# A change to a kernel

A Trainium2 kernel in raw Bass. Each change is traced through the code before it is run; then its result is given, and at the end why.

## The inputs

From the reference program:

~~~python
kernel_name = 'mk_xattn_ffn_d2_seqx_r8_d4d31c'
~~~

The reference program's inputs, by name, type and shape:

~~~text
x: float32 [16, 128, 128]
ctx_1024: float32 [16, 128, 128]
L0_xattn_Wq: float32 [128, 8]
L0_xattn_bq: float32 [8]
L0_xattn_Wout: float32 [128, 128]
L0_xattn_bout: float32 [128]
L0_ffn_fc1_A: float32 [32, 128, 64]
L0_ffn_fc1_B: float32 [32, 64, 512]
L0_ffn_fc2_A: float32 [32, 512, 64]
L0_ffn_fc2_B: float32 [32, 64, 128]
L0_ffn_fc1_logits: float32 [32]
L0_ffn_fc2_logits: float32 [32]
L1_xattn_Wq: float32 [128, 128]
L1_xattn_bq: float32 [128]
L1_xattn_Wk: float32 [128, 128]
L1_xattn_bk: float32 [128]
L1_xattn_Wv: float32 [128, 128]
L1_xattn_bv: float32 [128]
L1_xattn_Wo: float32 [128, 128]
L1_xattn_bo: float32 [128]
L1_ffn_w_r1: float32 [128, 32]
L1_ffn_b_r1: float32 [32]
L1_ffn_w_r2: float32 [32, 8]
L1_ffn_b_r2: float32 [8]
L1_ffn_w_h1: float32 [128, 32]
L1_ffn_b_h1: float32 [32]
L1_ffn_w_h2: float32 [32, 1]
L1_ffn_b_h2: float32 [1]
L1_ffn_expert_w1: float32 [8, 256, 64]
L1_ffn_expert_b1: float32 [8, 64]
L1_ffn_expert_w2: float32 [8, 64, 384]
L1_ffn_expert_b2: float32 [8, 384]
L1_ffn_w_s1: float32 [256, 64]
L1_ffn_b_s1: float32 [64]
L1_ffn_w_s2: float32 [64, 384]
L1_ffn_b_s2: float32 [384]
L1_ffn_shared_weight: float32 []
L1_ffn_w_f1: float32 [128, 256]
L1_ffn_b_f1: float32 [256]
L1_ffn_w_f2: float32 [256, 128]
L1_ffn_b_f2: float32 [128]
L1_ffn_integration_weight: float32 [128]
L1_ffn_mu: float32 [128]
~~~

## The kernel

This version passes the check below. Parts that the changes do not touch are left out, as marked.

~~~python
import numpy as np
import concourse.bass as bass
from concourse import mybir
from contextlib import ExitStack
B, S, D = 16, 128, 128
T = B * S
CH = 512
NCH = T // CH
BPC = CH // S
DH, HEADS = 8, 16
NF = S // 2 + 1
TOPK = int(2 * np.log(256))
PRIM, RANK, FF = 32, 64, 512
KC = PRIM * RANK // 128
FT = FF // 128
E, H, HT = 8, 64, 4
# ... lines 17 to 29 left out
PACK_B = [("ew1", 128, 2 * E * H), ("ws1", 128, 4 * H), ("wq", 128, D),
          ("wf1", 128, 2 * D), ("wh1", 128, 4 * 32), ("wh1f", 128, 32), ("bq", 128, 1),
          ("wr1", 128, 32), ("br1", 32, 1), ("wr2", 33, E), ("bh1", 128, 1),
          ("wh2", 128, 1), ("bh2", 128, 1), ("eb1", 128, HT), ("bs1", 128, 1), ("bf1", 128, 2),
          ("wf2", 128, 2 * D), ("bf2", 128, 1), ("iw", 128, 1), ("mu", 128, 1), ("sw", 128, 1),
          ("tile_expert", 128, HT), ("bias_expert", 128, 1), ("iota", 128, E), ("others", 128, 128),
          ("sel_e", 128, 3), ("bs2", 128, 3)]
PACK_C = [("ew2", 128, HT * 3 * D), ("ws2", 128, 3 * D), ("eb2", 128, 3 * D)]
# ... lines 38 to 43 left out
def build(nc, d_xtok, d_xT, d_ctxT, d_packA, d_packB, d_packC, d_a1, d_b1, d_a2, d_b2, d_out):
    F, BF, U32 = mybir.dt.float32, mybir.dt.bfloat16, mybir.dt.uint32
    FR = mybir.dt.float32r
# ... lines 47 to 52 left out
    with ctx:
        def sb(name, shape, dt=F):
            return ctx.enter_context(nc.sbuf_tensor(name, shape, dt))
        sems = {}
        def sem(name):
            if name not in sems:
                sems[name] = ctx.enter_context(nc.semaphore(name))
            return sems[name]
# ... lines 61 to 63 left out
        xT = sb("xT", [128, T])
        ctxT_at = (nc.sbuf_base + 31) // 32 * 32
        ctxT = sb("ctxT", [128, T])
# ... lines 67 to 70 left out
        a1_f = sb("a1", [128, KC * D])
        b2_at = (nc.sbuf_base + 31) // 32 * 32
        b2_f = sb("b2", [128, KC * D])
        a1 = a1_f[:, :].rearrange("p (k d) -> p k d", k=KC)
# ... lines 75 to 90 left out
        ps = ctx.enter_context(nc.psum_tensor("ps", [128, 8 * CH], F))
# ... lines 92 to 127 left out
        lrs = sb("lrs", [128, 2, BPC])
        zz_at = (nc.sbuf_base + 31) // 32 * 32
        zz = sb("zz", [128, 4 * CH])
        ztok = zz[:, 0:2 * CH].rearrange("p (a b d) -> p a b d", a=2, b=BPC)
        zT = zz[:, 2 * CH:4 * CH].rearrange("p (a n) -> p a n", a=2)
        hB = hB_f[:, :].rearrange("p (a f n) -> p a f n", a=2, f=FT)
        att = ring[:, 0:10 * CH].rearrange("p (w a n) -> p w a n", w=5, a=2)
        qT = att[:, 0]
        bqs = sb("bqs", [128, 1])
        bvo = sb("bvo", [128, 1])
        nmax = sb("nmax", [128, 2, BPC])
        nms = sb("nms", [128, 2, BPC])
        prob = att[:, 2].rearrange("p a (b k) -> p a b k", b=BPC)
        psum_ = sb("psum_", [128, 2, BPC])
        prec = sb("prec", [128, 2, BPC])
# ... lines 143 to 149 stand in the diff
        ident_h = nc.alloc_sbuf_tensor_at("ident_h", [128, 128], BF, offset=pA_at + 4 * (colA["sf"][1] // 8 * 8))
        rt = sb("rt", [128, 7, B])
        pq_2 = sb("pq", [128, 2, 2 * BPC])
        sq_2 = sb("sq", [128, 2, 2 * BPC])
        swc = sb("swc", [128, 8])
        cf2 = sb("cf2", [128, 2, B])
        minus_1 = sb("minus_1", [128, 2 * BPC])
        IDX0 = 14 * CH
        idx = ring[:, IDX0:IDX0 + T].bitcast(BF).rearrange("p (c a n) -> p c a n", c=NCH, a=2)
        m72 = xtok_f[:, 0:T // 2].bitcast(BF)
        cb = hB_f[:, :].rearrange("p (c a n) -> p c a n", c=NCH, a=2)
        bp_e = sb("bp_e", [128, 3 * D], BF)
# ... lines 162 to 164 left out
        brem = ctxT[:, 2 * CH:2 * CH + 6 * D]
# ... lines 166 to 168 left out
        vT = a1_f
        hid_f = sb("hid", [128, HT * CH])
        hid = hid_f[:, :].rearrange("p (f n) -> p f n", f=HT)
        hs = wz[:, 2 * CH:3 * CH]
        hsh = sb("hsh", [128, 2, CH], FR)
        hm = (wz[:, 0:2 * CH].rearrange("p (k n) -> p k n", k=2),
              ring[:, IDX0 + T:IDX0 + T + 2 * CH].rearrange("p (k n) -> p k n", k=2))
        hm_even_at = (nc.sbuf_base + 31) // 32 * 32
        hm_even = sb("hm_even", [128, 2, NT, CH], FR)
        packC = nc.alloc_sbuf_tensor_at("packC", [128, nC], F, offset=hm_even_at)[:, :]
        def C(name):
            r, at, n = colC[name]
            return packC[0:r, at:at + n]
        last_w = nc.alloc_sbuf_tensor_at("last_w", [128, 6 * CH], F, offset=hm_even_at)[:, :]\
            .rearrange("p (a k n) -> p a k n", a=2, k=3)
        hm_odd = nc.alloc_sbuf_tensor_at("hm_odd", [128, 2, NT, CH], FR, offset=ring_at)
        ew2_hi = sb("ew2_hi", [128, HT * 3 * D], FR)
# ... lines 186 to 191 stand in the diff
        w1x_hi = placed("w1x_hi", W1C, b2_at)
        w1x_lo = placed("w1x_lo", W1C, pB_at + 4 * colB["ew1"][1])
        x_hi, x_lo = (placed(n, CH, xtok_at + 4 * (2 + i) * CH) for i, n in enumerate(("x_hi", "x_lo")))
        wf1_hi = placed("wf1_hi", 2 * D, b2_at + 4 * (W1C + CH))
        wf1_lo = placed("wf1_lo", 2 * D, pA_at + 4 * (nA - 2 * D))
        wh1_hi = sb("wh1_hi", [128, 128], FR)[:, :]
        wh1_lo = placed("wh1_lo", 128, pB_at + 4 * colB["wh1"][1])
        wh2s = sb("wh2s", [128, 1], FR)
        xn_hi, xn_lo = placed("xn_hi", CH, ctxT_at + 4 * 3 * CH), placed("xn_lo", CH, zz_at + 4 * 2 * CH)
        h1s = placed("h1s", CH, kv_at + 4 * 7 * CH)
        v_hi, v_lo = placed("v_hi", CH, b2_at + 4 * W1C), placed("v_lo", CH, pA_at)
        bg = kv[:, 0:6 * CH].rearrange("p (a k n) -> p a k n", a=2, k=3)
        ne = kv[:, 6 * CH:7 * CH]
        th = kv[:, 7 * CH:8 * CH]
        al = ctxT[:, 0:3 * CH].rearrange("p (k n) -> p k n", k=3)
        fh = zz[:, 0:2 * CH].rearrange("p (f n) -> p f n", f=2)
        xn = zz[:, 2 * CH:3 * CH]
        h1 = zz[:, 3 * CH:4 * CH]
        rr = ctxT[:, 3 * CH:4 * CH]
        res = xT
        def ck(c):
            return slice(c * CH, (c + 1) * CH)
        ident = A("ident")
        block = ctx.enter_context(nc.Block())
        def hid_bank(s, j):
            if s <= 1:
                return bank[((2, 3), (7, 6))[s][order(s).index(j) % 2]]
            return bank[(6, 7)[j % 2]]
        def order(s):
# ... lines 221 to 228 stand in the diff
            return bank[2 + g % 2][:, 0:VB * VK].rearrange("p (b n) -> p b n", b=VB)
        STEPS = ITER * NCH
        ALPHA, BETA, GATE = 0, 1, 2
        def parts(s):
            return (BETA, GATE) if s < NCH else (BETA, ALPHA, GATE)
        def group(s, i):
            return 2 * s + i if s < NCH else 2 * NCH + 3 * (s - NCH) + i
        def group_of(s, part):
            return group(s, parts(s).index(part))
        def owner(n):
            s = next(r for r in range(STEPS) if n < group(r, len(parts(r))))
            return s, parts(s)[n - group(s, 0)]
        LAST = group(STEPS - 1, 2)
        def group_ps(n):
            at = (n + 1) % 2 * 3 * CH
            return ps[:, at:at + 3 * CH].rearrange("p (k n) -> p k n", k=3)
        HC = CH // 2
        def cut(i):
            return slice(i * HC, (i + 1) * HC)
        def refined(engine, n):
# ... lines 249 to 254 stand in the diff
            for which, c in (("att", t - 1), ("ffn", t + 2), ("rt", t - 2)):
                if 0 <= c < NCH:
                    LN[which, c] = len(LN)
        @block.sync
        def _(sp):
            for dst, src, name in ((pA[:, :], d_packA, "in_A"),
                                   (ctxT[:, 0:T // 2], d_ctxT[:, 0:T // 2], "in_ctx_0"),
                                   (ctxT[:, T // 2:T], d_ctxT[:, T // 2:T], "in_ctx_1"),
                                   (xtok[:, :, :], d_xtok, "in_xtok"), (xT[:, :], d_xT, "in_x"),
                                   (a1[:, :, :], d_a1, "in_a1")):
                sp.dma_start(dst, src).then_inc(sem(name), 16)
            for i in range(4):
                sp.dma_start(b1_piece(i), d_b1[:, i * KP:(i + 1) * KP, :]).then_inc(sem(f"in_b1_{i}"), 16)
            sp.dma_start(b2[:, :, :], d_b2).then_inc(sem("in_b2"), 16)
            for f in range(FT):
                if f:
                    sp.wait_ge(sem("w1_piece"), f)
# ... lines 272 to 277 stand in the diff
            for i in range(2):
                part = slice((NCH - 1) * CH + i * HC, (NCH - 1) * CH + (i + 1) * HC)
                sp.wait_ge(sem("res"), NCH + i)
                sp.dma_start(d_out[:, part], res[:, part]).then_inc(sem("out"), 16)
            sp.wait_ge(sem("out"), 16 * (NCH + 1))
        @block.gpsimd
        def _(pool):
            pool.memset(mhalf[:, :], -0.5).then_inc(sem("mhalf"), 1)
            pool.memset(ones[:, :], 1.0).then_inc(sem("ones"), 1)
            pool.memset(minus_1[:, :], -1.0).then_inc(sem("minus_1"), 1)
            pool.wait_ge(sem("mhalf"), 1)
            pool.wait_ge(sem("veps"), 1)
            pool.tensor_tensor(rstd[:, :], veps[:, :], mhalf[:, :], ALU.pow).then_inc(sem("rstd"), 1)
# ... lines 291 to 299 stand in the diff
            pooled = [0]
            def link(ins):
                pooled[0] += 1
                ins.then_inc(sem("pool_chain"), 1)
                pool.wait_ge(sem("pool_chain"), pooled[0])
            def weigh(c):
                t = slice(c * BPC, (c + 2) * BPC)
                pq, sq = pq_2[:, :, :], sq_2[:, :, :]
                pool.wait_ge(sem("de"), c // 2 + 1)
                pool.wait_ge(sem("first"), c // 2 + 1)
                link(pool.tensor_scalar(pq[:, 1, :], rt[:, 6, t], 1.0, None, ALU.add))
                link(pool.tensor_tensor(pq[:, 0, :], pq[:, 1, :], minus_1[:, :], ALU.pow))
                link(pool.tensor_tensor(pq[:, 1, :], rt[:, 6, t], pq[:, 0, :], ALU.mult))
                link(pool.tensor_scalar(pq, pq, swc[:, 4:5], None, ALU.mult))
                link(pool.tensor_tensor(sq, pq, rt[:, 5, t].unsqueeze(1).to_broadcast([128, 2, 2 * BPC]), ALU.mult))
                link(pool.tensor_tensor(pq, pq, sq, ALU.subtract))
                for k in range(2):
                    pool.tensor_tensor(cf2[:, k, t], sq[:, k, :], pq[:, 1 - k, :], ALU.add)\
                        .then_inc(sem("cf2"), 1)
                pool.wait_ge(sem("cf2"), c + 2)
# ... lines 320 to 329 stand in the diff
            for i, n in enumerate(("log1", "log2")):
                act.activation(lg_e[:, i, :], A(n), ACT.Exp, bias=lg_n[:, i:i + 1],
                               accum_out=lg_n[:, 2 + i:3 + i]).then_inc(sem("lge"), 1)
            act.wait_ge(sem("cw_ps"), 1)
            act.activation(cw[:, :, :], bank[1][0:NF, 0:2 * D].rearrange("p (a d) -> p a d", a=2),
                           ACT.Copy).then_inc(sem("cw"), 1)
            act.wait_ge(sem("wvo_ps"), 1)
            act.activation(A("wv"), bank[6][:, 0:D], ACT.Copy).then_inc(sem("wvo"), 1)
            for g in range(VG):
                b0, nb = g * VB, min(VB, B - g * VB)
                act.wait_ge(sem("v_ps"), g + 1)
                act.wait_ge(sem("k8"), g + 1)
                act.activation(vtok[:, b0:b0 + nb, :], vk_bank(g)[:, 0:nb, 0:D], ACT.Copy)\
                    .then_inc(sem("v"), 1)
            for c in range(NCH):
                act.wait_ge(sem("k_ps"), c + 1)
                act.activation(kT[:, ck(c)], bank[6 + c % 2][:, :], ACT.Identity, bias=A("bk"))\
# ... lines 347 to 349 left out
            act.wait_ge(sem("w1_ps"), 1)
            act.activation(w1[:, :], bank[6][:, :], ACT.Copy).then_inc(sem("w1"), 1)
            act.wait_ge(sem("y_ps"), 1)
            act.activation(yb[:, :], bank[4][:, 0:128], ACT.Identity, bias=A("bout")).then_inc(sem("yb"), 1)
            def ln_evac(which, c, dst):
                act.wait_ge(sem("zt_ps"), LN[which, c] + 1)
                act.activation(dst, bank[6][:, :], ACT.Copy).then_inc(sem("z"), 1)
# ... lines 357 to 371 left out
            def q_evac(c):
# ... lines 373 to 377 left out
                act.activation(qT[:, c % 2, :], bank[5][:, :], ACT.Identity, bias=bqs[:, 0:1], scale=SCALE)\
# ... lines 379 to 387 left out
            def r1_gelu(c):
# ... lines 389 to 391 left out
                act.activation(r1[0:32, c % 2, :], router_bank(c)[0:32, :], ACT.Gelu, bias=W("br1"))\
                    .then_inc(sem("r1"), 1)
            def second_exp(c):
                act.wait_ge(sem("dl"), c // 2 + 1)
                t = slice(c * BPC, (c + 2) * BPC)
                act.activation(rt[:, 6, t], rt[:, 4, t], ACT.Exp).then_inc(sem("de"), 1)
            def expand_evac(c, ba, bb):
                for k in range(2):
                    act.wait_ge(sem("idx_ps"), 2 * c + k + 1)
                    act.activation(idx[:, c, k, :], bank[(ba, bb)[k]][:, :], ACT.Copy)\
                        .then_inc(sem("idx"), 1)
            def weights_evac(c, ba, bb):
                for k in range(2):
                    act.wait_ge(sem("c_ps"), 2 * c + k + 1)
                    act.activation(cb[:, c, k, :], bank[(ba, bb)[k]][:, :], ACT.Copy).then_inc(sem("cb"), 1)
            def hidden_gelus(s, tiles=range(HT + 1)):
                for j in tiles:
                    act.wait_ge(sem("hid_ps"), 5 * s + order(s).index(j) + 1)
                    if j == HT:
                        if s >= 1:
                            act.wait_ge(sem("hsl"), s)
                        act.activation(hs, hid_bank(s, HT), ACT.Gelu, bias=W("bs1")).then_inc(sem("hs"), 1)
                        if s >= 2:
                            act.wait_ge(sem("part_ps"), group(s - 1, 0))
                        act.activation(hsh[:, s % 2, :], hid_bank(s, HT), ACT.Gelu, bias=W("bs1"))\
                            .then_inc(sem("hsu"), 1)
                    else:
                        if s >= 1:
                            act.wait_ge(sem("hm") if j else sem("hlo"), (HT - 1) * (s - 1) + j if j else hlo_at(s - 1, 0))
                        if s == 0 and j == order(0)[0]:
                            act.wait_ge(sem("bp"), 1)
                            act.wait_ge(sem("ew2_lo"), 2)
                        if j == 0:
                            if s >= 2:
                                act.wait_ge(sem("part_ps"), group(s - 1, 0))
                            act.activation(masked(s)[:, 0, 0, :], hid_bank(s, 0), ACT.Gelu,
# ... lines 428 to 433 left out
            act.activation(ew2_hi[:, :], C("ew2"), ACT.Copy).then_inc(sem("ew2_hi"), 1)
            act.activation(ws2_hi[:, :], C("ws2"), ACT.Copy).then_inc(sem("ew2_hi"), 1)
            act.wait_ge(sem("w2_ps"), 1)
            act.activation(w2[:, :, :], bank[7][:, :].rearrange("p (a d) -> p a d", a=FT), ACT.Copy)\
# ... lines 438 to 440 left out
            for t in range(NCH):
# ... lines 442 to 452 left out
                if t + 2 < NCH:
                    z_ffn(t + 2)
                if a:
                    exps(t - 1)
                if t == 1:
                    act.wait_ge(sem("in_B"), 16)
                    act.activation(swc[:, 0:1], W("sw"), ACT.Exp, scale=-1.0).then_inc(sem("swe"), 1)
                    act.activation(w1x_hi, pB[:, colB["ew1"][1]:colB["ew1"][1] + W1C], ACT.Copy)\
                        .then_inc(sem("w1x_hi"), 1)
                    act.activation(wf1_hi, W("wf1"), ACT.Copy).then_inc(sem("wf1_hi"), 1)
                    act.activation(wh1_hi, W("wh1"), ACT.Copy).then_inc(sem("wf1_hi"), 1)
                    act.activation(wh2s[:, :], W("wh2"), ACT.Copy).then_inc(sem("wf1_hi"), 1)
# ... lines 465 to 470 stand in the diff
            second_exp(0)
            expand_evac(0, 2, 3)
            hidden_gelus(0, (1, 2))
            ln_evac("rt", 2, xi[:, ck(2)])
            hidden_gelus(0, (0, 3))
            r1_gelu(2)
            hidden_gelus(0, (HT,))
            expand_evac(1, 3, 5)
            hidden_gelus(1, (1,))
            ln_evac("rt", 3, xi[:, ck(3)])
            hidden_gelus(1, (0,))
            r1_gelu(3)
            hidden_gelus(1, (2, 3, HT))
            def state_high(s):
                c = s % NCH
                act.wait_ge(sem("hid_ps"), 5 * s)
                if s >= NCH:
                    act.wait_ge(sem("xi"), c + 1)
                act.activation(x_hi, xi[:, ck(c)], ACT.Copy).then_inc(sem("xhi"), 1)
                if s >= NCH:
                    act.wait_ge(sem("v1"), c + 1)
                    act.activation(v_hi, vT[:, ck(c)], ACT.Copy).then_inc(sem("vhi"), 1)
# ... lines 493 to 506 left out
            def refine2(s):
# ... lines 508 to 510 left out
                act.activation(rr, bank[7], ACT.Identity, bias=bfi[:, 0:1], scale=iwh[:, 0:1])\
                    .then_inc(sem("rr"), 1)
                act.wait_ge(sem("h2_ps"), s + 1)
                act.activation(th, bank[6], ACT.Tanh, bias=bh2h[:, 0:1], scale=0.5)\
                    .then_inc(sem("th"), 1)
            def squashed(s, part):
# ... lines 517 to 519 left out
                if part == BETA:
                    if s >= NCH:
                        act.wait_ge(sem("xi"), s % NCH + 1)
                    else:
                        act.wait_ge(sem("z"), LN["rt", s] + 1)
                    act.activation(ne, xi[:, ck(s % NCH)], ACT.Identity, bias=W("mu"), scale=-1.0)\
                        .then_inc(sem("ne"), 1)
                act.wait_ge(sem("part_ps"), n + 1)
                out = (al, bg[:, 0], bg[:, 1])[part]
                f, scale, bias = (ACT.Softplus, 1.0, W("bs2", BETA, BETA + 1)) if part == BETA else \
                    (ACT.Tanh, 0.5, bs2h[:, part:part + 1])
                act.activation(out[:, 0], group_ps(n)[:, 0], f, scale=scale, bias=bias).then_inc(sem("squash"), 1)
                act.activation(out[:, 1:3], group_ps(n)[:, 1:3], f, scale=scale).then_inc(sem("squash"), 1)
            def last_gate():
                n = group_of(STEPS - 1, GATE)
                for k in range(2):
                    act.wait_ge(sem("stream_ps"), k + 1)
                    act.activation(bg[:, 1, k], group_ps(n)[:, k, :], ACT.Tanh, scale=0.5,
                                   bias=0.0 if k else bs2h[:, GATE:GATE + 1]).then_inc(sem("stream"), 1)
                act.wait_ge(sem("stream_ps"), 3)
                for i in range(2):
                    act.activation(bg[:, 1, 2, cut(i)], group_ps(n)[:, 2, cut(i)], ACT.Tanh, scale=0.5)\
# ... lines 542 to 552 left out
            def last_halt(i):
# ... lines 554 to 556 left out
                act.activation(th[:, cut(i)], bank[4 + i][:, 0:HC], ACT.Tanh, bias=bh2h[:, 0:1], scale=0.5)\
# ... lines 558 to 593 left out
        def _(dve):
# ... lines 595 to 600 left out
            for i, n in enumerate(("log1", "log2")):
# ... lines 602 to 622 left out
            for i in range(2):
                for half in range(2):
                    p = slice(64 * half, 64 * half + 64)
# ... lines 626 to 637 left out
            link(dve.tensor_tensor(qt[:, 1], qps, qt[:, 0], ALU.subtract))
# ... lines 639 to 646 left out
            for n, (i, j) in enumerate(((0, 0), (1, 1), (0, 1), (1, 0))):
                last = dve.tensor_tensor_reduce(out=junk[:, n, :], in0=fr[:, i, 0, :], in1=fr[:, j, 1, :],
                                                scale=1.0, scalar=0.0, op0=ALU.mult, op1=ALU.add,
# ... lines 650 to 654 left out
            dve.tensor_scalar(red[:, 5:6], red[:, 3:4], red[:, 2:3], A("a1"), ALU.subtract, ALU.mult)\
# ... lines 656 to 672 left out
            link(dve.tensor_tensor_reduce(out=ecor[:, 1, :], in0=ecor[:, 0, :], in1=junk[:, 4, :],
                                          scale=1.0, scalar=0.0, op0=ALU.mult, op1=ALU.add,
                                          accum_out=red[:, 7:8]))
            dve.reciprocal(red[:, 8:9], red[:, 7:8]).then_inc(sem("wspec"), 1)
            for n, name in enumerate(("cf", "sf")):
                dve.tensor_tensor_reduce(out=junk[:, n, :], in0=ecor[:, 1, :], in1=A(name),
                                         scale=1.0, scalar=0.0, op0=ALU.mult, op1=ALU.add,
# ... lines 680 to 689 left out
            dve.scalar_tensor_tensor(ab_f[:, 3, :], vs, wc, ab_f[:, 1, :], ALU.mult, ALU.subtract)\
# ... lines 691 to 696 left out
            for c in range(NCH):
                xv = xT[:, ck(c)].rearrange("p (b h c) -> p b h c", b=BPC, h=HEADS)
# ... lines 699 to 713 left out
            def ln_scale(which, c):
                n = LN[which, c]
                t = bank[n % 2]
                dve.wait_ge(sem("lrs"), n + 1)
                if n >= 2:
                    dve.wait_ge(sem("zt_ps"), n - 1)
                for j in range(BPC):
                    dve.tensor_scalar(ztok[:, n % 2, j, :], t[:, j * D:(j + 1) * D], lmv[:, n % 2, j, 0:1],
                                      lrs[:, n % 2, j:j + 1], ALU.subtract, ALU.mult)\
                        .then_inc(sem("ztok"), 1)
            def ffn_add(c):
                dve.wait_ge(sem("fo_ps"), c + 1)
                dve.tensor_tensor(xT[:, ck(c)], bank[4][:, :], xT[:, ck(c)], ALU.add)\
# ... lines 727 to 745 left out
            def att_add(c):
                dve.wait_ge(sem("o_ps"), c + 1)
                dve.scalar_tensor_tensor(xT[:, ck(c)], bank[7][:, :], bvo[:, 0:1], xT[:, ck(c)],
                                         ALU.add, ALU.add).then_inc(sem("x3"), 1)
            def logits(c):
                t = slice(c * BPC, (c + 1) * BPC)
# ... lines 752 to 754 left out
            def route(c):
                t = slice(c * BPC, (c + 2) * BPC)
# ... lines 757 to 768 left out
                dve.tensor_tensor(rt[:, 4, t], rt[:, 2, t], rt[:, 0, t], ALU.subtract).then_inc(sem("dl"), 1)
# ... lines 770 to 774 left out
                dve.tensor_tensor(rt[:, 5, t], rt[:, 1, t], rt[:, 3, t], ALU.is_lt).then_inc(sem("first"), 1)
            def slot_masks(c):
                dve.wait_ge(sem("idx"), 2 * c + 2)
                for k in range(2):
                    p = slice(64 * k, 64 * k + 64)
                    dve.tensor_scalar(m72[p, ck(c)], idx[p, c, k, :], W("bias_expert")[p], None, ALU.is_equal)\
                        .then_inc(sem("m72"), 1)
            def kept(s, j):
                c = s % NCH
                dve.wait_ge(sem("hid"), hid_at(s, j))
                if j == 1:
                    dve.wait_ge(sem("idx"), 2 * (c + 1))
# ... lines 787 to 811 stand in the diff
                c = s % NCH
                if s >= 1:
                    dve.wait_ge(sem("hid_ps"), 5 * s)
                if s < 2:
                    dve.tensor_copy(x_hi, xi[:, ck(c)]).then_inc(sem("xhi"), 1)
                dve.wait_ge(sem("xhi"), s + 1)
                dve.tensor_tensor(x_lo, xi[:, ck(c)], x_hi.bitcast(F), ALU.subtract).then_inc(sem("xlo"), 1)
                if s >= NCH:
# ... lines 820 to 838 stand in the diff
                dve.tensor_tensor(hsh[64:128, s % 2, :], hs[64:128, :], hsh[64:128, s % 2, :].bitcast(F),
                                  ALU.subtract).then_inc(sem("hsl"), 1)
            ln_stats("ffn", 0)
            ln_scale("ffn", 0)
            def consts():
                dve.wait_ge(sem("in_B"), 16)
                dve.tensor_scalar(bqs[:, :], W("bq"), SCALE, None, ALU.mult).then_inc(sem("bqs"), 1)
                dve.tensor_scalar(iwh[:, :], W("iw"), 0.5, None, ALU.mult).then_inc(sem("consts"), 1)
                dve.tensor_scalar(bfi[:, :], W("bf2"), W("iw"), 0.5, ALU.mult, ALU.mult).then_inc(sem("consts"), 1)
                dve.tensor_scalar(bh2h[:, :], W("bh2"), 0.5, None, ALU.mult).then_inc(sem("consts"), 1)
                dve.tensor_copy(others[:, :], W("others")).then_inc(sem("others"), 1)
                dve.tensor_copy(ident_h[:, :], ident).then_inc(sem("others"), 1)
# ... lines 851 to 857 left out
            def bias_parts():
# ... lines 859 to 861 left out
                link(dve.tensor_tensor(brem[:, 0:3 * D], bias, piece[:, 0, 0:3 * D], ALU.subtract))
                link(dve.tensor_copy(piece[:, 1, 0:3 * D], brem[:, 0:3 * D]))
                link(dve.tensor_tensor(brem[:, 3 * D:6 * D], brem[:, 0:3 * D], piece[:, 1, 0:3 * D],
                                       ALU.subtract))
# ... lines 866 to 869 left out
                dve.scalar_tensor_tensor(bp_e[:, :], piece[:, 2, 0:3 * D], W(sel, 2, 3), bp_e[:, :],
                                         ALU.mult, ALU.add).then_inc(sem("bp"), 1)
            def weights_low():
                dve.wait_ge(sem("ew2_hi"), 2)
                dve.tensor_tensor(ew2_lo[:, :], C("ew2"), ew2_hi[:, :].bitcast(F), ALU.subtract)\
                    .then_inc(sem("ew2_lo"), 1)
                dve.tensor_tensor(ws2_lo[:, :], C("ws2"), ws2_hi[:, :].bitcast(F), ALU.subtract)\
                    .then_inc(sem("ew2_lo"), 1)
# ... lines 878 to 882 left out
            for t in range(NCH):
# ... lines 884 to 899 left out
                if t == 2:
                    shared_share()
                    dve.wait_ge(sem("w1x_hi"), 1)
                    dve.tensor_tensor(w1x_lo, pB[:, colB["ew1"][1]:colB["ew1"][1] + W1C],
                                      w1x_hi.bitcast(F), ALU.subtract).then_inc(sem("w1x_lo"), 1)
                    dve.wait_ge(sem("wf1_hi"), 3)
                    dve.tensor_tensor(wf1_lo, W("wf1"), wf1_hi.bitcast(F), ALU.subtract).then_inc(sem("wf1_lo"), 1)
                    dve.tensor_tensor(wh1_lo, W("wh1"), wh1_hi.bitcast(F), ALU.subtract).then_inc(sem("wf1_lo"), 1)
                    dve.tensor_tensor(wh2s[64:96, :], W("wh2")[64:96, :], wh2s[64:96, :].bitcast(F),
                                      ALU.subtract).then_inc(sem("wf1_lo"), 1)
                if a:
                    att_pt(t - 1)
                if t == 3:
                    dve.wait_ge(sem("z"), LN["rt", 0] + 1)
                    state_split(0)
# ... lines 915 to 923 left out
            slot_masks(0)
            kept(0, 1)
            att_norm(3)
            lower(0, 1)
            kept(0, 2)
            att_pt(3)
            lower(0, 2)
# ... lines 931 to 933 left out
            state_split(1)
            ln_scale("rt", 3)
            slot_masks(1)
            lower(0, 0)
            kept(0, 3)
            lower(0, 3)
            shared_halves(0)
            kept(1, 1)
# ... lines 942 to 944 left out
            def last_factors():
                s, c = STEPS - 1, NCH - 1
                v = vT[:, ck(c)]
                def twice(a):
                    return a.unsqueeze(1).to_broadcast([128, 2, CH])
                dve.wait_ge(sem("part_ps"), group(s - 1, 2) + 1)
# ... lines 951 to 955 left out
            def stepped(s):
                c, it2 = s % NCH, s >= NCH
                x, v = xi[:, ck(c)], vT[:, ck(c)]
# ... lines 959 to 994 left out
            def last_stepped():
                s = STEPS - 1
                x, g = xi[:, ck(s % NCH)], bg[:, 1]
                for k in range(2):
                    dve.wait_ge(sem("stream"), k + 1)
                    link(dve.scalar_tensor_tensor(g[:, k], g[:, k], 1.0, al[:, k], ALU.add, ALU.mult))
                    link(dve.scalar_tensor_tensor(g[:, 0], g[:, k], 0.05, g[:, 0] if k else x, ALU.mult, ALU.add))
                dve.wait_ge(sem("h1_ps"), s)
                for i in range(2):
                    dve.wait_ge(sem("stream"), 3 + i)
                    link(dve.scalar_tensor_tensor(g[:, 2, cut(i)], g[:, 2, cut(i)], 1.0, al[:, 2, cut(i)],
                                                  ALU.add, ALU.mult))
                    dve.scalar_tensor_tensor(xn[:, cut(i)], g[:, 2, cut(i)], 0.05, g[:, 0, cut(i)],
                                             ALU.mult, ALU.add).then_inc(sem("xn"), 1)
            def last_refine():
                c = (NCH - 1) * CH
# ... lines 1011 to 1017 stand in the diff
                    link(dve.scalar_tensor_tensor(rr[:, cut(i)], bank[3 * (1 - i)][:, 0:HC], W("bf2"), th[:, cut(i)],
                                                  ALU.add, ALU.mult))
                    dve.tensor_tensor(res[:, out], xT[:, out], rr[:, cut(i)], ALU.add).then_inc(sem("res"), 1)
            def refine(s):
                c = s % NCH
                dve.wait_ge(sem("rr"), s + 1)
                dve.wait_ge(sem("th"), s + 1)
                link(dve.scalar_tensor_tensor(rr, th, 1.0, rr, ALU.add, ALU.mult))
# ... lines 1026 to 1032 stand in the diff
                if s >= 1:
                    refined(dve, s)
                dve.tensor_copy(xn_hi, xn).then_inc(sem("xnhi"), 1)
                dve.wait_ge(sem("xnhi"), s + 1)
                dve.tensor_tensor(xn_lo, xn, xn_hi.bitcast(F), ALU.subtract).then_inc(sem("xnlo"), 1)
            def halt_low(s):
                dve.wait_ge(sem("h1"), s + 1)
                dve.tensor_tensor(h1s[32:64, :], h1[32:64, :], h1s[32:64, :].bitcast(F), ALU.subtract)\
                    .then_inc(sem("h1lo"), 1)
            for s in range(STEPS):
                if s >= 1:
                    stepped(s - 1)
# ... lines 1045 to 1059 left out
        def _(pe):
            def mm(out, lhsT, rhs, start=True, stop=True):
                return pe.matmul(out, lhsT, rhs, start=start, stop=stop)
# ... lines 1063 to 1071 left out
            for g in range(VG):
# ... lines 1073 to 1077 left out
                for j in range(min(VB, B - g * VB)):
                    b = g * VB + j
                    last = mm(vk_bank(g)[:, j, :], ctxT[:, b * S:(b + 1) * S],
                              pA[:, colA["wv"][1]:colA["wv"][1] + VK])
                last.then_inc(sem("v_ps"), 1)
            for c in range(NCH):
# ... lines 1084 to 1087 left out
                mm(bank[6 + c % 2][:, :], A("wk"), ctxT[:, ck(c)]).then_inc(sem("k_ps"), 1)
            pe.wait_ge(sem("in_x"), 16)
            for b in range(B):
                last = mm(bank[0][:, b * DH:(b + 1) * DH], xT[:, b * S:(b + 1) * S], A("wq8"))
            last.then_inc(sem("q8_ps"), 1)
            def compose_w1(i):
# ... lines 1094 to 1097 left out
                last.then_inc(sem("w1_ps" if i == KC // KP - 1 else "w1_piece"), 1)
# ... lines 1099 to 1122 left out
            def ln_tok(which, c, ready):
# ... lines 1124 to 1127 left out
                for j in range(BPC):
                    t = c * BPC + j
                    last = pe.transpose(bank[n % 2][:, j * 128:(j + 1) * 128], xT[:, t * 128:(t + 1) * 128],
# ... lines 1131 to 1133 left out
            def busy(n, out):
                for _ in range(n):
                    pe.wait_ge(sem("ew2_hi"), 1)
                    mm(out, ew2_hi[:, 0:D], ew2_hi[:, 0:CH])
            def ln_zt(which, c):
# ... lines 1139 to 1143 left out
                busy(FILL.get((which, c), 0), bank[6])
# ... lines 1145 to 1192 left out
            def router1(c):
# ... lines 1194 to 1197 left out
                mm(router_bank(c)[0:32, :], W("wr1"), xi[:, ck(c)]).then_inc(sem("r1_ps"), 1)
            def router2(c):
                pe.wait_ge(sem("r1"), c + 1)
                for j in range(BPC):
                    last = mm(router_bank(c)[:, j * E:(j + 1) * E], r1[:, c % 2, j * 128:(j + 1) * 128], W("wr2"))
# ... lines 1203 to 1220 left out
            def hidden(s, tiles=range(HT + 1)):
# ... lines 1222 to 1226 left out
                for j in tiles:
                    o, wd = (j * 128, E * H) if j < HT else (2 * E * H, 2 * H)
                    at = order(s).index(j)
                    if at >= 2:
                        pe.wait_ge(sem("hid"), HT * s + at - 1)
# ... lines 1232 to 1242 left out
                    out, w = hid_bank(s, j), slice(o, o + 128)
                    if j == 0:
                        pe.wait_ge(sem("others"), 1)
                        pe.wait_ge(sem("m72"), 2 * (c + 1))
                        mm(out, others[:, :], m72[:, ck(c)], stop=False)
# ... lines 1248 to 1250 left out
                    if it2:
                        w = slice(o + wd, o + wd + 128)
# ... lines 1253 to 1270 left out
            for t in range(NCH):
# ... lines 1272 to 1274 left out
                if t == 2:
                    pe.wait_ge(sem("r1one"), 1)
# ... lines 1277 to 1322 left out
            hidden(0, (HT,))
            router2(2)
            ln_tok("rt", 3, "x3")
            pe.wait_ge(sem("hid"), HT)
            expand(1, 3, 5)
            pe.wait_ge(sem("bp"), 1)
            pe.wait_ge(sem("ew2_lo"), 2)
            def controls(s, part, before=None, between={}):
                c = s % NCH
                n = group_of(s, part)
                o = slice(part * D, (part + 1) * D)
                sh, lo, hi = (bank[3 * ((n + 1) % 2) + k] for k in range(3))
                top, bot = slice(0, 64), slice(64, 128)
                m = masked(s)
                h = hsh[:, s % 2, :]
                rows_last = part == BETA
                def weights(w, j):
                    return w[:, j * 3 * D + part * D:j * 3 * D + (part + 1) * D]
# ... lines 1341 to 1345 left out
                def row_tiles(first):
                    pe.wait_ge(sem("m72"), 2 * (c + 1))
                    pe.wait_ge(sem("hsl"), s + 1)
                    pe.wait_ge(sem("hlo"), hlo_at(s, 0))
                    w_hi, w_lo = weights(ew2_hi, 0), weights(ew2_lo, 0)
                    mm(lo, bp_e[top, o], m72[top, ck(c)], start=first, stop=False)
                    mm(hi, bp_e[bot, o], m72[bot, ck(c)], start=first, stop=False)
                    mm(lo, w_hi[top, :], m[top, 0, 0, :], start=False, stop=False)
                    mm(hi, w_hi[bot, :], m[bot, 0, 0, :], start=False, stop=False)
                    mm(lo, w_lo[top, :], m[top, 0, 0, :], start=False, stop=False)
                    mm(hi, w_lo[bot, :], m[bot, 0, 0, :], start=False, stop=False)
                    mm(lo, w_hi[top, :], m[top, 1, 0, :], start=False, stop=not first)
                    mm(hi, w_hi[bot, :], m[bot, 1, 0, :], start=False, stop=not first)
# ... lines 1359 to 1361 left out
                    pe.wait_ge(sem("lg"), 3)
                elif n == 1:
                    pe.wait_ge(sem("hsu"), 1)
                    pe.wait_ge(sem("lg"), 4)
                else:
                    pe.wait_ge(sem("squash"), 2 * (n - 1))
                if not rows_last:
                    row_tiles(True)
                    if before:
                        before()
                    shared(False)
                for i in (1, 3, 5, 2, 4, 6) if n == LAST else range(1, NT):
# ... lines 1374 to 1383 stand in the diff
                        last.then_inc(sem("stream_ps"), 1)
                if rows_last:
                    shared(True)
                    last = row_tiles(False)
                if n != LAST:
                    last.then_inc(sem("part_ps"), 1)
            def refine_a(s):
                pe.wait_ge(sem("wf1_lo"), 3)
                pe.wait_ge(sem("xnlo"), s + 1)
                for j in range(2):
                    w = slice(j * 128, (j + 1) * 128)
                    if s >= 1:
# ... lines 1396 to 1408 left out
            def refine_b(s):
                pe.wait_ge(sem("fhg"), 2 * s + 2)
                pe.wait_ge(sem("h1lo"), s + 1)
                if s + 3 < STEPS:
                    pe.wait_ge(sem("hid"), HT * (s + 4))
# ... lines 1414 to 1420 left out
            for s in range(STEPS):
# ... lines 1422 to 1425 left out
                if s == 0:
                    def next_hidden():
# ... lines 1428 to 1433 left out
                        hidden(1, (3, HT))
                    def weights_0():
                        pe.wait_ge(sem("hid"), 2 * HT)
# ... lines 1437 to 1444 left out
                def expand_3():
                    pe.wait_ge(sem("hid"), 3 * HT)
# ... lines 1447 to 1462 left out
                controls(s, BETA, between={1: {2: expand_3, 5: weights_1}, 2: {3: weights_2, 6: weights_3}}.get(s, {}))
# ... lines 1464 to 1468 left out
            for k in range(4):
                mm(bank[3], ew2_hi[:, 0:D], masked(STEPS - 1)[:, 0, 1, :])
            for i in range(2):
                pe.wait_ge(sem("xn"), STEPS + i)
                for k, w in enumerate((W("wh1f"), W("wf1", 0, 128), W("wf1", 128, 256))):
# ... lines 1474 to 1485 left out
def kernel(**inputs):
# ... lines 1487 to 1499 left out
    shape_only = {"cl": np.cos(ang).T, "sl": np.sin(ang).T, "cf": np.cos(ang), "sf": np.sin(ang),
# ... lines 1501 to 1504 left out
              "tile_expert": np.repeat(np.array(ORDER).reshape(HT, 2).T - E, H, axis=0),
# ... lines 1506 to 1519 left out
    parts.update(
# ... lines 1521 to 1531 left out
        ew2=x("expert_w2")[order].reshape(HT, 128, 3 * D).transpose(1, 0, 2).reshape(128, -1),
# ... lines 1533 to 1544 left out
    arrays = {
        "xtok": np.ascontiguousarray(g["x"].transpose(1, 0, 2)),
        "xT": np.ascontiguousarray(g["x"].transpose(2, 0, 1).reshape(D, T)),
        "ctxT": np.ascontiguousarray(g["ctx_1024"].transpose(2, 0, 1).reshape(D, T)),
# ... lines 1549 to 1563 left out
~~~

## The check

Each version is built for the chip and then run in the instruction-level simulator with its race detector on. The run must end, and the outputs must be finite and agree with the reference within bounds. A version can fail by a data race, a semaphore race, a deadlock, NaN or inf, wrong values, a read of memory that it has not written, or a refusal by the build. The simulator fills memory that was never written with NaN and refuses most reads of bytes that still belong to an earlier tile. The race detector takes semaphore waits and drains, with what follows from them, as order. Queue order serves between TensorE's matmuls and transposes, except in the row-tile case below; on another engine it does not order a compute instruction's write after an earlier compute instruction's read, whatever the distance. It also counts as data races, when nothing orders them, two engines on one PSUM bank and 32-partition quadrant, reads included; two matmuls from different row tiles of one tiling mode into one bank and quadrant; and two Pool instructions in which different Q7 cores both read or both write the same 16 partitions, the cores being counted from each operand's start partition. A wait on an engine's compute instruction covers its earlier compute instructions. Most reads of SBUF or PSUM bytes last written under another tensor's name are refused, padding included.

## Change 1, to the kernel above

~~~diff
--- before.py
+++ after.py
@@ -143,7 +143,7 @@
         pn = att[:, 3].rearrange("p a (b k) -> p a b k", b=BPC)
         pT = att[:, 4].rearrange("p a (b k) -> p a b k", b=BPC)
         xi = sb("xi", [128, T])
-        r1 = ctxT[0:33, 0:2 * CH].rearrange("p (a n) -> p a n", a=2)
+        r1 = a1_f[0:33, 0:2 * CH].rearrange("p (a n) -> p a n", a=2)
         lg = sb("lg", [128, B, E])
         eq_2 = sb("eq", [128, 2 * BPC, E])
         tif = sb("tif", [128, B, 2], BF)
@@ -186,6 +186,8 @@
         ew2_lo = sb("ew2_lo", [128, HT * 3 * D], FR)
         ws2_hi = sb("ws2_hi", [128, 3 * D], FR)
         ws2_lo = sb("ws2_lo", [128, 3 * D], FR)
+        ew2_neg, ew2_low_neg = (nc.alloc_sbuf_tensor_at(n, [128, 2 * 3 * D], FR, offset=ctxT_at + 4 * i * 6 * D)
+                                for i, n in enumerate(("ew2_neg", "ew2_low_neg")))
         W1C = 2 * E * H + 4 * H
         def placed(name, cols, at):
             return nc.alloc_sbuf_tensor_at(name, [128, cols], FR, offset=at)[:, :]
@@ -221,8 +223,20 @@
             return {0: (1, 2, 0, 3, HT), 1: (1, 0, 2, 3, HT)}.get(s, tuple(range(HT + 1)))
         def hid_at(s, j):
             return HT * s + order(s).index(j) + 1
+        MOVED = (1, 2, 3)
+        def lowered(s):
+            return {0: (1, 2, 0, 3), 1: (1, 0)}.get(s, (0, 1) if s in MOVED else (0, 1, 2, 3))
         def hlo_at(s, j):
-            return HT * s + ((3, 1, 2, 4)[j] if s == 0 else j + 1)
+            return sum(len(lowered(r)) for r in range(s)) + lowered(s).index(j) + 1
+        def hhi_at(s, j):
+            return (HT - 1) * s + {1: (2, 3, 1), 2: (2, 1, 3), 3: (2, 1, 3)}.get(s, (1, 2, 3)).index(j) + 1
+        def negated(s, j):
+            return s in MOVED and j >= 2
+        def low_ready(engine, s, j):
+            if negated(s, j):
+                engine.wait_ge(sem(f"hlo_{j}"), 16 * (MOVED.index(s) + 1))
+            else:
+                engine.wait_ge(sem("hlo"), hlo_at(s, j))
         def router_bank(c):
             return bank[1] if c == NCH - 1 else bank[4]
         def vk_bank(g):
@@ -249,6 +263,10 @@
             engine.wait_ge(sem("xi") if n <= NCH else sem("res"), n if n <= NCH else n - NCH)
         def masked(s):
             return hm_odd if s % 2 else hm_even
+        def high_of(s, j):
+            return masked(s)[:, 0, 2 * j - 1:2 * j + 1, :]
+        def low_of(s, j):
+            return masked(s)[:, 1, 2 * j - 1:2 * j + 1, :]
         SLOTS = NCH + 2
         LN = {("ffn", 0): 0, ("ffn", 1): 1}
         for t in range(SLOTS):
@@ -272,6 +290,10 @@
                 sp.dma_start(a2_piece(f), d_a2[:, :, f * 128:(f + 1) * 128]).then_inc(sem(f"in_a2_{f}"), 16)
             sp.dma_start(pB[:, :], d_packB).then_inc(sem("in_B"), 16)
             sp.dma_start(packC, d_packC).then_inc(sem("in_C"), 16)
+            for s in MOVED:
+                for j in (2, 3):
+                    sp.wait_ge(sem("hhi"), hhi_at(s, j))
+                    sp.dma_start(low_of(s, j).bitcast(F), high_of(s, j).bitcast(F)).then_inc(sem(f"low_{j}"), 16)
             for c in range(NCH - 1):
                 sp.wait_ge(sem("res"), c + 1)
                 sp.dma_start(d_out[:, ck(c)], res[:, ck(c)]).then_inc(sem("out"), 16)
@@ -291,9 +313,12 @@
             pool.wait_ge(sem("rstd"), 1)
             pool.wait_ge(sem("v_ps"), VG)
             pool.wait_ge(sem("k_ps"), NCH)
-            pool.memset(r1[32:33, :, :], 1.0).then_inc(sem("r1one"), 1)
-            pool.wait_ge(sem("r1one"), 1)
             for n in range(3 * NCH):
+                if n == 2:
+                    pool.wait_ge(sem("w1_ps"), 1)
+                    pool.wait_ge(sem("lrs"), 2)
+                    pool.memset(r1[32:33, :, :], 1.0).then_inc(sem("r1one"), 1)
+                    pool.wait_ge(sem("r1one"), 1)
                 pool.wait_ge(sem("lve"), n + 1)
                 pool.tensor_tensor(lrs[:, n % 2, :], lve[:, n % 2, :], mhalf[:, 0:BPC], ALU.pow)\
                     .then_inc(sem("lrs"), 1)
@@ -320,10 +345,17 @@
             pool.wait_ge(sem("minus_1"), 1)
             pool.wait_ge(sem("share"), 1)
             weigh(0)
-            weigh(2)
+            for n, s in enumerate(MOVED):
+                for j in (2, 3):
+                    pool.wait_ge(sem(f"low_{j}"), 16 * (n + 1))
+                    pool.dma_start(low_of(s, j), hm[j % 2], accum_op=ALU.add).then_inc(sem(f"hlo_{j}"), 16)
+                if s == 1:
+                    weigh(2)
             for s in range(NCH):
                 pool.wait_ge(sem("xi"), s + 1)
-                pool.dma_start(xT[:, ck(s)], xi[:, ck(s)], accum_op=ALU.add).then_inc(sem(f"xsum_{s}"), 16)
+                if s:
+                    pool.wait_ge(sem("xsum"), 16 * s)
+                pool.dma_start(xT[:, ck(s)], xi[:, ck(s)], accum_op=ALU.add).then_inc(sem("xsum"), 16)
         @block.scalar
         def _(act):
             act.wait_ge(sem("lgn"), 2)
@@ -465,6 +497,12 @@
                 if q:
                     ln_evac("rt", t - 2, xi[:, ck(t - 2)])
                     r1_gelu(t - 2)
+                if t == 2:
+                    act.wait_ge(sem("bp"), 1)
+                    act.wait_ge(sem("ew2_lo"), 2)
+                    for out, w in ((ew2_neg, ew2_hi), (ew2_low_neg, ew2_lo)):
+                        act.activation(out[:, :], w[:, 2 * 3 * D:].bitcast(F), ACT.Copy, scale=-1.0)\
+                            .then_inc(sem("ew2_neg"), 1)
             z_att(3)
             q_evac(3)
             exps(3)
@@ -787,25 +825,30 @@
                 if j == 3:
                     dve.wait_ge(sem("hlo"), hlo_at(s, 1))
                 elif s >= 1:
-                    dve.wait_ge(sem("hlo"), HT * s - (j - 1))
+                    low_ready(dve, s - 1, 2 if j == 2 else 3)
                 dve.scalar_tensor_tensor(hm[j % 2], idx[:, c, :, :], W("tile_expert", j, j + 1),
                                          hid[:, j, :].unsqueeze(1).to_broadcast([128, 2, CH]),
                                          ALU.is_equal, ALU.mult).then_inc(sem("hm"), 1)
+            def high(s, j):
+                if s >= 2:
+                    dve.wait_ge(sem("part_ps"), group(s - 1, 0))
+                dve.wait_ge(sem("hm"), (HT - 1) * s + j)
+                if negated(s, j):
+                    dve.tensor_scalar(high_of(s, j), hm[j % 2], -1.0, None, ALU.mult).then_inc(sem("hhi"), 1)
+                else:
+                    dve.tensor_copy(high_of(s, j), hm[j % 2]).then_inc(sem("hhi"), 1)
             def lower(s, j):
-                out = masked(s)
-                if j == 0:
+                if j:
+                    high(s, j)
+                    dve.wait_ge(sem("hhi"), hhi_at(s, j))
+                    dve.tensor_tensor(low_of(s, j), hm[j % 2], high_of(s, j).bitcast(F), ALU.subtract)\
+                        .then_inc(sem("hlo"), 1)
+                else:
+                    if s >= 2:
+                        dve.wait_ge(sem("part_ps"), group(s - 1, 0))
                     dve.wait_ge(sem("hid"), hid_at(s, 0))
                     dve.wait_ge(sem("hhi_0"), s + 1)
-                    if s >= 2:
-                        dve.wait_ge(sem("part_ps"), group(s - 1, 0))
-                if j:
-                    i = slice(2 * j - 1, 2 * j + 1)
-                    dve.wait_ge(sem("hm"), (HT - 1) * s + j)
-                    dve.tensor_copy(out[:, 0, i, :], hm[j % 2]).then_inc(sem("hhi"), 1)
-                    dve.wait_ge(sem("hhi"), (HT - 1) * s + j)
-                    dve.tensor_tensor(out[:, 1, i, :], hm[j % 2], out[:, 0, i, :].bitcast(F), ALU.subtract)\
-                        .then_inc(sem("hlo"), 1)
-                else:
+                    out = masked(s)
                     dve.tensor_tensor(out[:, 1, 0, :], hid[:, 0, :], out[:, 0, 0, :].bitcast(F), ALU.subtract)\
                         .then_inc(sem("hlo"), 1)
             def state_split(s):
@@ -820,19 +863,35 @@
                     dve.wait_ge(sem("vhi"), c + 1)
                     dve.tensor_tensor(v_lo, vT[:, ck(c)], v_hi.bitcast(F), ALU.subtract).then_inc(sem("vlo"), 1)
             def hidden_masked(s, next_state):
-                if s >= 2:
-                    kept(s, 1)
+                if s == 1:
+                    kept(s, 2)
+                    high(s, 2)
+                    lower(s, 1)
+                    kept(s, 3)
+                    high(s, 3)
+                    lower(s, 0)
+                    state_split(s + 1)
+                    slot_masks(s + 1)
+                    shared_halves(s)
+                    return
+                kept(s, 1)
                 kept(s, 2)
+                if s in MOVED:
+                    high(s, 2)
                 if next_state:
                     state_split(s + 1)
                 lower(s, 0)
                 lower(s, 1)
                 kept(s, 3)
-                lower(s, 2)
+                if s in MOVED:
+                    high(s, 3)
+                else:
+                    lower(s, 2)
                 if s <= 2:
                     slot_masks(s + 1)
                 shared_halves(s)
-                lower(s, 3)
+                if s not in MOVED:
+                    lower(s, 3)
             def shared_halves(s):
                 dve.wait_ge(sem("hs"), s + 1)
                 dve.wait_ge(sem("hsu"), s + 1)
@@ -1011,7 +1070,7 @@
                 for i in range(2):
                     dve.wait_ge(sem("lth"), i + 1)
                     link(dve.tensor_scalar(th[:, cut(i)], th[:, cut(i)], 1.0, iwh[:, 0:1], ALU.add, ALU.mult))
-                dve.wait_ge(sem(f"xsum_{NCH - 1}"), 16)
+                dve.wait_ge(sem("xsum"), 16 * NCH)
                 for i in range(2):
                     out = slice(c + i * HC, c + (i + 1) * HC)
                     dve.wait_ge(sem("lf2_ps"), i + 1)
@@ -1026,7 +1085,7 @@
                 if s < NCH:
                     dve.tensor_tensor(xi[:, ck(c)], xi[:, ck(c)], rr, ALU.add).then_inc(sem("xi"), 1)
                 else:
-                    dve.wait_ge(sem(f"xsum_{c}"), 16)
+                    dve.wait_ge(sem("xsum"), 16 * (c + 1))
                     dve.tensor_tensor(res[:, ck(c)], xT[:, ck(c)], rr, ALU.add).then_inc(sem("res"), 1)
             def state_next_split(s):
                 dve.wait_ge(sem("xn"), s + 1)
@@ -1374,10 +1433,15 @@
                     j, k = TILES[i]
                     if i in between:
                         between[i]()
-                    pe.wait_ge(sem("hlo"), hlo_at(s, j))
+                    low_ready(pe, s, j)
                     out = hi if k else lo
-                    mm(out, weights(ew2_hi, j), m[:, 0, i, :], start=rows_last and j == 1, stop=False)
-                    mm(out, weights(ew2_lo, j), m[:, 0, i, :], start=False, stop=False)
+                    if negated(s, j):
+                        pe.wait_ge(sem("ew2_neg"), 2)
+                        w_hi, w_lo = weights(ew2_neg, j - 2), weights(ew2_low_neg, j - 2)
+                    else:
+                        w_hi, w_lo = weights(ew2_hi, j), weights(ew2_lo, j)
+                    mm(out, w_hi, m[:, 0, i, :], start=rows_last and j == 1, stop=False)
+                    mm(out, w_lo, m[:, 0, i, :], start=False, stop=False)
                     last = mm(out, weights(ew2_hi, j), m[:, 1, i, :], start=False,
                               stop=not rows_last and j == HT - 1)
                     if n == LAST and j == HT - 1:
~~~

### Trace

1. Hunks, in order.
 - `r1`: from `ctxT[0:33, 0:2*CH]` to `a1_f[0:33, 0:2*CH]`.
 - `ew2_neg`, `ew2_low_neg`: two FR tensors of 768 columns placed on `ctxT`.
 - `MOVED`, `lowered`, `hlo_at`, `hhi_at`, `negated`, `low_ready`: new counts for `hlo` and `hhi`, new semaphores `hlo_2`, `hlo_3`.
 - `high_of`, `low_of`: slices of `masked(s)`.
 - Sync queue: six copies high to low, waiting on `hhi`, raising `low_2`, `low_3`.
 - Pool: `r1` memset moved to loop trip n == 2; six accumulating DMAs; `xsum_{s}` merged into `xsum`.
 - Scalar, t == 2: two negating copies, `ew2_neg`.
 - Vector: `kept`, new `high`, `lower`, `hidden_masked`; waits on `xsum`.
 - Tensor: `low_ready`, negated weights.

2. `r1` on `a1_f`. Does it destroy live `a1`? Pool's memset waits `w1_ps` 1, and Scalar waits `w1_ps` before any router gelu, so composition of w1 has finished reading. `vT = a1_f` overlaps too: `vT` chunk 0 covers r1 slot 0, chunk 1 covers slot 1. The group n == 1 matmuls wait `lg` 4, so the router has finished its four chunks before step 0's gate group completes; chunk 1 of `vT` belongs to a later step. Name stays "a1" throughout. Closed as far as printed.

3. The memset at partition 32 is served by core 0 counted from its start, while the `pow` writes over 128 partitions serve 32-47 with core 2. `pool.wait_ge(sem("lrs"), 2)` orders the earlier pows and `r1one` orders the later ones. Deadlock on `w1_ps`? w1 lands in bank 6, which the zt transposes also use, and Scalar drains `w1_ps` ahead of every `ln_evac`; w1 therefore cannot depend on the third `lrs`. Closed.

4. Negated weights. Columns are 0..767 and 768..1535 of `ctxT`, ending at 3*CH. `xn_hi` starts at 3*CH: no overlap. `brem` occupies 1024..1791, and Scalar waits `bp` 1 before writing. `al` takes 0..1535, but it is first written for ALPHA at step 4 after a `part_ps` that follows step 3's reads in TensorE order. The read of `ew2_hi` on the engine that wrote it is covered through `ew2_lo` 2. Where Vector calls `bias_parts` and `weights_low` relative to slot t = 2 is left out; no verdict rests on it.

5. Arithmetic of the scheme. High holds -h; Sync copies -h to low; Pool adds hm, giving hm - h. The products use -w times -h, and w times the low part. The sign is right. The accumulating DMA is on Pool, where the Trainium skill places accumulate and cast. Its wait on the copy's full 16 follows the same page's rule on dependent DMAs. Closed.

6. `hlo` counts. Step 0 calls lower in order 1, 2, 0, 3: `lowered(0)` agrees, total 4. Step 1 in `hidden_masked(1)` calls `lower(s, 1)` then `lower(s, 0)`: `(1, 0)` agrees, values 5 and 6. Steps 2 and 3: 0 then 1, agrees. `kept(1, 3)` waits `hlo_at(1, 1)` = 5, already raised. Closed.

7. `hhi` counts, by hand. `hhi_at(s, j)` is 3*s plus the place of j in the listed order. Step 0: the highs come from `lower(0, 1)`, `lower(0, 2)`, `lower(0, 3)`, giving 1, 2, 3; the list `(1, 2, 3)` agrees.
 Step 2: `high(s, 2)`, then `lower(s, 1)` with its own high, then `high(s, 3)`: order 2, 1, 3, and the list for 2 and 3 is `(2, 1, 3)`. Agrees.
 Step 1: the branch is `kept(s, 2)`, `high(s, 2)`, `lower(s, 1)`, `kept(s, 3)`, `high(s, 3)`, `lower(s, 0)`. The increments are j=2 to 4, j=1 to 5, j=3 to 6. The list for 1 is `(2, 3, 1)`, so `hhi_at(1, 2)` = 4, `hhi_at(1, 3)` = 5, `hhi_at(1, 1)` = 6. The last two are swapped against the code.
 Could an omitted line hold a further increment? `high` is a new name, so unchanged omitted lines cannot call it, and all four step-0 lowers are printed. `lower(1, 1)` in the omitted lines would be a second call for the same tile. No.

8. First consequence, on Vector. In `lower(1, 1)`, `high(1, 1)` raises `hhi` to 5, then `dve.wait_ge(sem("hhi"), hhi_at(s, j))` asks for 6. The sixth increment is `high(1, 3)`, later on the same queue. Vector stops there for good.

9. Second consequence, on Sync. For s = 1, j = 2 it waits 4 and copies `high_of(1, 2)`, which is written. For j = 3 it waits 5 and copies `high_of(1, 3)`. The value 5 comes from `high(1, 1)`, just before Vector blocks, and nothing else holds Sync back between these two copies. So this copy is issued while `high(1, 3)` has not run and never will.

10. What lies under that read? `masked(1)` is `hm_odd` at `ring_at`, first used in step 1. `high_of(1, 3)` is tiles 5:7 of the first half, columns 5*CH to 7*CH of the ring. `att = ring[:, 0:10 * CH]` covers those columns: `prob` is 4*CH..6*CH and `pn` 6*CH..8*CH, written under the name "ring". Under the name `hm_odd`, tile 0 comes from Scalar, tiles 1:3 from `high(1, 1)`, tiles 3:5 from `high(1, 2)`; tiles 5:7 have no writer yet. The check refuses most reads of bytes last written under another tensor's name.

11. Which shows first? The Sync copy starts as soon as `hhi` is 5, with the other engines still finishing what they can. The stall is only seen when nothing can move. With Vector blocked, no later write can give those bytes to `hm_odd`, so the read is bad on every schedule.

12. Remaining places. `xsum` serializes Pool's adds: each waits `16 * s` before the next, so `16 * (c + 1)` covers chunk c. `low_2`, `low_3`, `hlo_2`, `hlo_3` each have one DMA in flight at a time, because the following copy needs a later `hhi`, which lies behind the previous `hlo_j` through `kept`. These close.

13. Weighing. The order list for step 1 contradicts `hidden_masked(1)`. That gives two certain faults: Sync copies `hm_odd` tiles 5:7 before they exist, and Vector waits on its own later increment. The copy is reached before the stall can be recognised, so the forecast is a refused read of ring bytes, with deadlock as the runner-up.

Verdict before the run: it reads memory that it has not written, or goes out of bounds (chance of passing: 2 in 100).

### Result

The version read memory that it had not written, or went out of bounds.

~~~text
RuntimeError: Attempt to read data for sbuf tensor hm_odd_52 (id: 61) accessed memory that's potentially conflicting with
  - ring (line 55, 
~~~

## Trying a fix

Step 7 names the fault: `hhi_at` lists step 1 as `(2, 3, 1)`. The message's `hm_odd_52` (id 61) against `ring` (line 55, then cut) fits steps 9 and 10: Sync copies `high_of(1, 3)` at count 5 instead of 6.

~~~diff
--- before.py
+++ after.py
@@ -230,5 +230,5 @@
             return sum(len(lowered(r)) for r in range(s)) + lowered(s).index(j) + 1
         def hhi_at(s, j):
-            return (HT - 1) * s + {1: (2, 3, 1), 2: (2, 1, 3), 3: (2, 1, 3)}.get(s, (1, 2, 3)).index(j) + 1
+            return (HT - 1) * s + {1: (2, 1, 3), 2: (2, 1, 3), 3: (2, 1, 3)}.get(s, (1, 2, 3)).index(j) + 1
         def negated(s, j):
             return s in MOVED and j >= 2
~~~

With `(2, 1, 3)`, Sync waits 6 for tile pair 3 and Vector waits 5 in `lower(1, 1)`, its own preceding increment. Reordering the code instead would break `kept(1, 3)`, which reuses `hm[1]` after `lower(1, 1)`. No new wait appears. The remaining risk is a second fault that the stall hid: Pool now runs `weigh(2)` behind step 1's copies, and the lines that place its readers are left out. Chance of passing: 85 in 100.

The patched version passed the check.

The pass confirms the corrected order for step 1 in the simulator; the patched version was not run on a chip. The patch cures the fault: tile 3's copy waits for count 6, and `lower(1, 1)` for the count its own `high` raises. It drops no printed overlap and no part of the change. The risk that the forecast named for `weigh(2)` did not show. No run tested the other hunks alone.

## Why change 1 failed

The rule that decides the case is the check's: most reads of SBUF or PSUM bytes last written under another tensor's name are refused, this copy's among them. A wait on a shared semaphore, whose increments come in one fixed order, protects a tile only if its count is at least the value that this tile's own increment reaches.

Before the change, `lower` raised `hhi` for tiles 1, 2, 3 in that order at every step, so `(HT - 1) * s + j` was right, and each printed wait on it followed its own increment on Vector's queue.

On a chip (not run) the copy would take stale bytes and Vector would wait for ever, by the code's own counts.

The trace in hindsight. The forecast was right, and steps 7, 9 and 10 decided it.

Step 6 is false where it says that `kept(1, 3)` waits 5, "already raised": in the failing version `lower(1, 1)` stops at its `hhi` wait, so `hlo` stays at 4 and `kept(1, 3)` is never reached. The `hlo` table itself is right.

The self-wait of step 8 follows from the code, but no run shows it; the patched version lacks it. Step 4 left the place of `bias_parts` and `weights_low` to omitted lines; the patched version's pass settles that for the simulator only.

To carry over. When a change reorders increments of one shared counting semaphore, whether the waits take their counts from a table or from a formula, list the increments in program order for each step with its own branch and compare them with the counts entry by entry, for every engine that waits on them.
